# A change to a kernel

A Trainium2 kernel in raw Bass for eight cores. Each change is traced through the code before it is run; then its result is given, and at the end why.

## The inputs

From the reference program:

~~~python
kernel_name = 'mk_hybrid_d1_jaxref_1024_317c5b'
~~~

The reference program's inputs, by name, type and shape, before any split over the cores:

~~~text
L0_attn_a_x: float32 [8, 2048, 1024]
L0_attn_a_q_proj_weight: float32 [1024, 1024]
L0_attn_a_k_proj_weight: float32 [1024, 1024]
L0_attn_a_v_proj_weight: float32 [1024, 1024]
L0_attn_a_o_proj_weight: float32 [1024, 1024]
L0_attn_b_Wq: float32 [1024, 1024]
L0_attn_b_Wv: float32 [1024, 1024]
L0_attn_b_Wg: float32 [1024, 1024]
L0_attn_b_Wo: float32 [1024, 1024]
L0_attn_b_beta: float32 [16]
L0_attn_b_ln_gamma: float32 [1024]
L0_attn_b_ln_beta: float32 [1024]
L0_ffn_gw1: float32 [256, 1024]
L0_ffn_gb1: float32 [256]
L0_ffn_gw2: float32 [8, 256]
L0_ffn_gb2: float32 [8]
L0_ffn_qWm: float32 [1024, 1024]
L0_ffn_qU: float32 [8, 1024, 16]
L0_ffn_qS: float32 [8, 16]
L0_ffn_qV: float32 [8, 16, 1024]
L0_ffn_qb: float32 [1024]
L0_ffn_kWm: float32 [1024, 1024]
L0_ffn_kU: float32 [8, 1024, 16]
L0_ffn_kS: float32 [8, 16]
L0_ffn_kV: float32 [8, 16, 1024]
L0_ffn_kb: float32 [1024]
L0_ffn_vWm: float32 [1024, 1024]
L0_ffn_vU: float32 [8, 1024, 16]
L0_ffn_vS: float32 [8, 16]
L0_ffn_vV: float32 [8, 16, 1024]
L0_ffn_vb: float32 [1024]
L0_ffn_oWm: float32 [1024, 1024]
L0_ffn_oU: float32 [8, 1024, 16]
L0_ffn_oS: float32 [8, 16]
L0_ffn_oV: float32 [8, 16, 1024]
L0_ffn_ob: float32 [1024]
~~~

## The kernel

This version passes the check below. Parts that the changes do not touch are left out, as marked.

~~~python
import numpy as np
import ml_dtypes
import concourse.bass as bass
import concourse.mybir as mybir
from concourse.bass_utils import run_bass_kernel_spmd
F32 = mybir.dt.float32
BF16 = mybir.dt.bfloat16
AF = mybir.ActivationFunctionType
ALU = mybir.AluOpType
AX = mybir.AxisListType
D = 1024
T = 2048
ND = 8
NT = 16
NP = 8
DH = 64
CH = 512
# ... lines 18 to 20 left out
FFN = ("f1", "f2")
# ... lines 22 to 24 left out
    if L not in FFN:
        return t + 3
    return t + 3 if t <= 7 else t + 6
class Grp:
    def __init__(self, kind, L, args, n, w, by="v", source=None):
        self.kind, self.L, self.args = kind, L, args
        self.n, self.w, self.by, self.source = n, w, by, source
        self.done_k = None
        self.f = self.rel = self.bank = None
        self.before = None
# ... lines 35 to 37 left out
        self.tiles = []
        self.pv = self.dn = None
class Att:
    def __init__(self, L, h, p, n):
        self.L, self.h, self.p = L, h, p
        self.n = n
        self.gi = None
class Plan:
    def __init__(self):
        self.steps = []
        self.at = {}
# ... lines 49 to 52 left out
        self.banks = [7]
        self.turn = 0
# ... lines 55 to 58 left out
    def step(self, *a):
        self.steps.append(a)
    def count(self, name, key=None, n=1):
# ... lines 62 to 87 left out
    def advance(self):
        self.tick += 1
        self.flush(upto=self.tick)
    def begin(self, grp):
        bank = self.banks[self.turn % len(self.banks)]
        self.turn += 1
        grp.bank = bank
        grp.before = self.bank_user.get(bank)
        self.bank_user[bank] = grp
        self.nf += 1
        grp.f = self.nf
        self.at[("f", grp.kind, grp.L) + grp.args] = grp.f
    def atoms(self, grp, i0, i1):
        if i0 == 0:
            if grp.kind == "T":
                self.flush(key=("ln", grp.L, grp.args[0]))
            self.begin(grp)
            if grp.kind == "O" and grp.args[1] == 0:
                self.ob(grp.L, grp.args[0] + 1)
        self.step("F", grp, i0, i1)
        if i1 == grp.n:
            if grp.by == "v":
                self.nv += 1
                grp.rel = self.nv
                self.at[("v", grp.kind, grp.L) + grp.args] = grp.rel
            else:
                self.na += 1
                grp.rel = self.na
                self.at[("a", grp.kind, grp.L) + grp.args] = grp.rel
            self.step("fe", grp)
            self.after(grp)
    def after(self, grp):
        L, k, a = grp.L, grp.kind, grp.args
# ... lines 121 to 129 left out
        elif k == "O" and a[1] == 1:
            t = a[0]
            self.step("xs", L, t)
            if L != "f2":
# ... lines 134 to 144 stand in the diff
        if self.raws[L]:
            self.step("rl", L, self.raws[L].pop(0), "evicted", rel)
    def xl(self, L, t):
        self.step("xl", L, t)
    def ob(self, L, t):
        if L in FFN and t < NT:
# ... lines 151 to 161 left out
    def dense(self, items):
        for it in items:
            if isinstance(it, Grp):
                self.atoms(it, 0, it.n)
                self.advance()
            else:
                self.do(it)
# ... lines 169 to 172 left out
def build_plan():
    P = Plan()
    def o_items(L, tiles, by="v"):
        out = []
        for i, t in enumerate(tiles):
# ... lines 178 to 180 left out
            if L != "f2" and i > 1:
                out.append(Grp("T", L, (tiles[i - 2],), ND, 0.35, by))
            out.append(Grp("O", L, (t, 1), ND, 1.0))
        if L != "f2":
            out += [Grp("T", L, (x,), ND, 0.35, by) for x in tiles[-2:]]
# ... lines 186 to 192 stand in the diff
        out = []
        ek, eq = [], []
        if L in FFN:
            if k_ch and p + 1 < NP:
                ek = [Grp("EK", L, (p + 1, i), 4, 0.35) for i in range(2)]
            nh, np_ = (h, p + 1) if p + 1 < NP else (h + 1, 0)
            if nh < 2:
                eq = [Grp("EQ", L, (nh, np_, i), 4, 0.35) for i in range(2)]
        elif (h, p) != (1, NP - 1):
            nx = (h, p + 1) if p + 1 < NP else (1, 0)
            out += [("wl", L, "K") + nx, ("wl", L, "Q") + nx]
        ks = [Grp("K", L, (p, ch), ND, 1.0) for ch in k_ch]
        qs = [Grp("Q", L, (h, p, cl), ND, 1.0) for cl in range(2)]
        nk = [Grp("NK", L, (p, ch // 2), 2, 1.0, source=ks[2 * i + 1]) for i, ch in enumerate(k_ch[::2])]
        nq = Grp("NQ", L, (h, p), 2, 1.0, source=qs[1])
        for g in nk + [nq]:
            P.at[("nid", g.kind, L) + g.args] = len(P.norms)
            P.norms.append(g)
        if len(ks) == 4:
            out += ks[:3] + [nk[0], ks[3]] + ek[:1] + [qs[0]] + ek[1:] + [nk[1], qs[1], nq] + eq
        elif len(ks) == 2:
            out += ks + [qs[0], nk[0], qs[1], nq]
        else:
            out += qs + [nq] + eq
        return out
# ... lines 218 to 229 left out
    P.do = do
    def needs(g):
        k, L, a = g.kind, g.L, g.args
# ... lines 233 to 254 left out
    def attention(L, h, jobs):
        P.banks, P.turn = [7], 0
# ... lines 257 to 283 left out
        for items, by in jobs:
# ... lines 285 to 296 left out
        def ready(e, k):
            it, early = e[0], e[2]
# ... lines 299 to 303 left out
        def run(e, k, a1):
            nonlocal cur, ai, done_w, credit
            it = e[0]
# ... lines 307 to 330 left out
        def fill(k):
# ... lines 332 to 342 left out
            it = e[0]
# ... lines 344 to 351 left out
        def close(c):
            P.nd += 1
            for x in pend:
                x.dn = P.nd
            P.step("D", list(pend))
# ... lines 357 to 364 stand in the diff
            P.step("ge", c.g, c)
            P.count("cx", ("cx", L, h, c.g.p))
            for i in range(18):
# ... lines 368 to 396 left out
        P.flush(key="gn")
        overdue(len(cyc))
        for st in rest:
# ... lines 400 to 409 left out
    P.banks, P.turn = [7, 0, 1, 2, 3], 0
# ... lines 411 to 419 left out
    P.do = do_x
    kq = {(g.kind,) + g.args: g for g in kq_items("a", 0, 0, (0, 1)) if isinstance(g, Grp)}
    items = [("norm", 0), ("norm", 1)]
# ... lines 423 to 432 left out
    P.flush(upto=P.tick + 5)
# ... lines 434 to 442 left out
    for p in range(2, NP):
# ... lines 444 to 447 left out
        jobs.append((x, p))
    jobs.append((late[NT - 1] + kq_items("a", 1, 0, (2, 3)), NP))
    attention("a", 0, jobs)
    P.flush(upto=P.tick + 5)
# ... lines 452 to 459 stand in the diff
            P.atoms(g, ND - 1, ND)
            P.advance()
        P.dense(its[4:])
        P.flush(upto=P.tick + 5)
# ... lines 464 to 472 stand in the diff
        P.raws[L] = seq
        if L == "f2":
            f_pre(L)
        P.step("f_load", L, P.ncy, P.nd)
        P.count("lr", ("lr", L))
        P.count("gl", ("gl", L))
        if L == "f1":
            tail("a")
# ... lines 481 to 506 stand in the diff
        for p in range(1, NP):
            jobs.append((kq_items(L, 0, p, (0, 1, 2, 3)), p))
        jobs.append((kq_items(L, 1, 0, ()), NP))
        attention(L, 0, jobs)
        P.flush(upto=P.tick + 5)
        second_half(L, ())
        P.flush(upto=P.tick + 5)
    def b_layer():
# ... lines 515 to 517 left out
        P.banks, P.turn = [7, 0, 1, 2, 3, 4, 5, 6], 0
# ... lines 519 to 521 left out
        for c in range(4):
            o, late = {}, []
            if c >= 1:
                its = o_items("b", list(range(4 * c - 4, 4 * c - c // 3)))
# ... lines 526 to 530 left out
            for d in range(ND):
                P.dense([Grp("bv", "b", (c, d), ND, 1.0), Grp("bq", "b", (c, d), ND, 1.0), ("ysq", c, d)])
                if c >= 1 and d < 2:
                    bap(c - 1, 6 + d)
                P.dense(o.get(d, []))
# ... lines 536 to 543 stand in the diff
                P.count("bz", ("bz", c, d))
                if d % 2:
                    P.count("bzg", ("bzg", c, d))
# ... lines 547 to 549 left out
                    bap(c, d - 2)
                if d % 2 and late:
                    P.dense([late.pop(0)])
# ... lines 553 to 559 stand in the diff
    tail("f2")
    return P
def _mk_consts():
# ... lines 563 to 577 left out
class Eng:
# ... lines 579 to 581 left out
    def wait_ge(self, sem, v):
        if v and v > self.seen.get(sem.name, 0):
            self.seen[sem.name] = v
            self.e.wait_ge(sem, v)
def build_program():
    nc = bass.Bass("TRN2", target_bir_lowering=False)
    P = build_plan()
    at = P.at
    dr = {}
    def din(name, shape, dtype=F32):
        dr[name] = nc.dram_tensor(name, shape, dtype, kind="ExternalInput")
    din("xin", [T, D])
    for w in ("aWv", "aWo", "fWv", "fWo", "bWo"):
        din(w, [D, D])
# ... lines 596 to 602 stand in the diff
    din("fbk", [128, 8])
    din("fbv", [128, D])
    din("fbo", [128, D])
    din("gw1", [128, ND * 256])
# ... lines 607 to 616 left out
    dr["y"] = nc.dram_tensor("y", [T, D], F32, kind="ExternalOutput")
    dr["Xs"] = nc.dram_tensor("Xs", [T, D], F32, kind="Internal")
# ... lines 619 to 622 left out
    KT = sb("KT", [128, 16384], BF16)
    VT = sb("VT", [128, 16384], BF16)
    W1 = sb("W1", [128, 8192], BF16)
# ... lines 626 to 649 left out
    def misc(n):
        a = MISC[:, mo[0]:mo[0] + n]
        mo[0] += n
        return a
    RING = [misc(1024) for _ in range(NRING)]
    QT = [misc(1024) for _ in range(2)]
    KS = misc(1024)
    QS = misc(1024)
    RAWB = [misc(2048) for _ in range(2)]
# ... lines 659 to 673 stand in the diff
    YQ = [MISC[:, 8192 + d * 512:8192 + (d + 1) * 512] for d in range(ND)]
    ST = [MISC[:, 12288 + i * 1024:12288 + (i + 1) * 1024].bitcast(F32) for i in range(2)]
    BM = [MISC[:, 14336 + i * 1024:14336 + (i + 1) * 1024].bitcast(F32) for i in range(4)]
    Z1 = [MISC[:, 18432 + i * 1024:18432 + (i + 1) * 1024].bitcast(F32) for i in range(2)] + PVF
# ... lines 678 to 680 left out
    PSD = [nc.alloc_psum_tensor(f"psd{i}", [128, 1024], F32) for i in range(2)]
    PSX = [nc.alloc_psum_tensor(f"psx{i}", [128, 512], F32) for i in range(4)]
    BK = [PSD[0][:, 0:512], PSD[0][:, 512:1024], PSD[1][:, 0:512], PSD[1][:, 512:1024],
# ... lines 684 to 689 left out
    def xt(L, dt, t0, n):
        return xcol(ARENA[L][0], dt, t0, n)
# ... lines 692 to 709 left out
    sem = nc.alloc_semaphore
    sSC, sPV, sDN, sFL = sem("t_score"), sem("t_pv"), sem("t_den"), sem("t_grp")
    aEX, aGE, aYQ, aGT, aBS = (sem("s_exp"), sem("s_grp"),
                                         sem("s_ysq"), sem("s_gate"), sem("s_bst"))
    vFE, vGE, vCX, vLN, vXN, vPR, vGT, vBS, vBA, vSF = (
        sem("v_grp"), sem("v_pvout"), sem("v_ctx"), sem("v_stat"), sem("v_xn"), sem("v_pool"),
        sem("v_gate"), sem("v_bst"), sem("v_bap"), sem("v_self"))
# ... lines 717 to 728 stand in the diff
    gNG, gRS, gSF = sem("g_guard"), sem("g_rstd"), sem("g_self")
    aLM = sem("s_lam")
    aSF = sem("s_self")
# ... lines 732 to 737 left out
    for st in P.steps:
        if st[0] == "xl":
            s_ = slot(st[1], st[2])
            n["xl"][s_] += 16
            dv[("xl", st[1], st[2])] = n["xl"][s_]
        elif st[0] == "xs":
            s_ = slot(st[1], st[2])
            n["xs"][s_] += 16
# ... lines 746 to 767 stand in the diff
        if s_ < 2:
            return RAW[s_]
# ... lines 770 to 776 stand in the diff
        return ARE[ARENA[L][1]][:, 8192 + 3 * 2048:16384].bitcast(F32)
    NGV, NGA = 16, 3
    def gate_v(L, n_):
        return (at[("gate", L)] - 1) * NGV + n_
    with nc.Block("main") as blk:
        @blk.tensor
        def _(t_):
            t = Eng(t_)
            mm = t_.matmul
            gates = [0]
            def operands(g):
                L, a, k = g.L, g.args, g.kind
                if g.before is not None:
                    if g.before.by == "v":
# ... lines 791 to 797 stand in the diff
                    for tt in range(hi + 1):
                        if ("v", "T", prev, tt) in at:
                            t.wait_ge(vFE, at[("v", "T", prev, tt)])
                        else:
                            t.wait_ge(aGE, at[("a", "T", prev, tt)])
                if k in ("NK", "NQ", "bs"):
                    t.wait_ge(dCO, NCO)
                if k == "V":
# ... lines 806 to 812 stand in the diff
                        key = ("v", e, L, a[0], 1) if k == "K" else ("v", e, L, a[0], a[1], 1)
                        t.wait_ge(vFE, at[key])
                    else:
                        h = (a[1] // 2) if k == "K" else a[0]
                        p = a[0] if k == "K" else a[1]
                        n_ = at[("wl", L, k, h, p)]
                        t.wait_ge(dWL[k][(n_ - 1) % 2], 16 * ((n_ - 1) // 2 + 1))
                elif k == "NK":
# ... lines 821 to 829 stand in the diff
                elif k == "O":
                    if L == "b":
                        t.wait_ge(dWL["O"], 32)
                    else:
                        t.wait_ge(vCX, at[("cx", L, a[0] // 8, NP - 2)])
                        if L == "a":
                            t.wait_ge(dWL["O"], 16)
                        else:
                            t.wait_ge(vFE, at[("v", "EO", L, 7, 1)])
# ... lines 839 to 841 left out
                elif k == "bs":
                    if a[1] == 0:
                        t.wait_ge(vFE, at[("v", "bq", "b", a[0], 7)])
                    else:
                        t.wait_ge(aYQ, 8 * a[0] + 8)
            def atom(g, i):
                L, a, k, o = g.L, g.args, g.kind, BK[g.bank]
# ... lines 849 to 856 stand in the diff
                    return mm(o, w[:, i * 128:(i + 1) * 128], xt(L, i, ch * CH, CH), start=st, stop=sp)
                if k == "Q":
                    h, p, cl = a
                    w = QS if L in FFN else QS2[(at[("wl", L, "Q", h, p)] - 1) % 2]
                    return mm(o, w[:, i * 128:(i + 1) * 128],
                              xt(L, i, h * 1024 + cl * CH, CH), start=st, stop=sp)
# ... lines 863 to 872 stand in the diff
                    p = a[0] if k == "EK" else a[1]
                    b = 4 * a[-1] + i
                    return mm(o[:, i * 128:(i + 1) * 128], LVT[x][:, b * 128:(b + 1) * 128],
# ... lines 876 to 888 left out
                if k == "bs":
                    c, w = a
                    src = YB[c % 2][i] if w == 0 else YQ[i]
                    return mm(o, ONES[:], src, start=st, stop=sp)
            for st in P.steps:
                if st[0] == "F":
# ... lines 895 to 897 left out
                    for i in range(st[2], st[3]):
                        if g.kind in ("bv", "bq", "bg") and g.args[0] == 0 and i == 0:
                            if g.kind == "bg":
                                t.wait_ge(dBG, 16 * ND)
                            else:
# ... lines 903 to 908 stand in the diff
                    if st[3] == g.n:
                        ins.then_inc(sFL, 1)
                elif st[0] == "att_on":
                    t.wait_ge(vFE, st[1])
                    t.wait_ge(aGE, st[2])
                elif st[0] == "att_off":
                    t.wait_ge(aEX, st[1])
                    t.wait_ge(vFE, st[2])
                elif st[0] == "b_begin":
                    t.wait_ge(vCX, at[("cx", "f1", 1, NP - 1)])
                elif st[0] == "S":
# ... lines 920 to 922 left out
                    t.wait_ge(vFE, at[("v", "Q", L, h, p, 1)])
                    t.wait_ge(vFE, at[("v", "K", L, p, c.tk // 4)])
# ... lines 925 to 934 left out
                elif st[0] == "PV":
                    c = st[1]
                    g = c.g
                    if c.tk == 0:
                        t.wait_ge(vFE, max(at[("v", "V", g.L, m, j)]
                                           for m in range(g.n) for j in range(2)))
                    va = VT[:, c.tk * 1024 + g.p * 128:c.tk * 1024 + (g.p + 1) * 128]
                    for (cl, s, msk, ti) in c.tiles:
                        if c.tk == 0 and g.gi > 1:
                            t.wait_ge(vGE, 3 * (g.gi - 1) - 2 + cl)
# ... lines 945 to 953 left out
                    ins.then_inc(sPV, 1)
                elif st[0] == "D":
                    if st[1][0].tk == 0 and st[1][0].g.gi > 1:
                        t.wait_ge(vGE, 3 * (st[1][0].g.gi - 1))
                    for c in st[1]:
                        g = c.g
                        for (cl, s, _, ti) in c.tiles:
                            r = RING[(ti - 1) % NRING]
                            lastk = c.tk == g.n - 1 - (4 if (g.L == "a" and cl == 0) else 0)
                            for hd in range(2):
                                q0 = 64 * cl + 32 * hd
                                ins = mm(DENB[q0:q0 + 32, s:CH], ONES[:, 0:32],
# ... lines 966 to 978 stand in the diff
                    for dt in range(ND):
                        o = BK[4][:, 16 + dt:17 + dt]
                        mm(o, ACC[src][:, dt * 128:(dt + 1) * 128], ONESF[:], start=True, stop=False)
                        mm(o, xn(src, NT - 2)[:, dt * 128:(dt + 1) * 128], ONES[:, 0:1],
                           start=False, stop=False)
# ... lines 984 to 995 stand in the diff
                                 GW2[:, i * 8:(i + 1) * 8], start=(i == 0), stop=(i == 1))
                    ins.then_inc(sGA, 1)
                    gates[0] += 1
        @blk.scalar
        def _(s_):
# ... lines 1001 to 1003 left out
            s_.dma_start(IDENTB[:], dr["IDENTB"][:]).then_inc(dID, 16)
            for dst, name in consts:
                s_.dma_start(dst, dr[name][:]).then_inc(dCO, 16)
            s.wait_ge(dCO, NCO)
            for st in P.steps:
                if st[0] == "E":
# ... lines 1010 to 1014 left out
                    for (cl, q0, _, ti) in c.tiles:
                        s.wait_ge(sSC, ti)
                        if ti > NRING:
                            o = at[("tile", ti - NRING)]
                            s.wait_ge(sPV, o.pv)
# ... lines 1020 to 1024 left out
                elif st[0] == "fe" and st[1].by == "a":
                    g = st[1]
                    L, a = g.L, g.args
                    s.wait_ge(sFL, g.f)
                    if g.kind == "T":
                        nx = NEXT[L]
                        src = BK[g.bank].bitcast(BF16).rearrange("p (a n) -> p a n", a=ND)
                        o = (a[0] // 8) * 8192 + (a[0] % 8) * 128
# ... lines 1033 to 1038 stand in the diff
                            s.wait_ge(vBA, at[("ba", c - 2, d)])
                        s_.activation(GT[c % 2][d], BK[g.bank], AF.Silu).then_inc(aGE, 1)
                elif st[0] == "b_begin":
                    s_.activation(LAM[:], BETA, AF.Sigmoid).then_inc(aLM, 1)
                elif st[0] == "ysq":
                    _, c, d = st
                    s.wait_ge(vFE, at[("v", "bq", "b", c, d)])
                    if c >= 1:
                        s.wait_ge(sFL, at[("f", "bs", "b", c - 1, 1)])
                    s_.activation(YQ[d], YB[c % 2][d], AF.Square).then_inc(aYQ, 1)
                elif st[0] == "bz":
                    _, c, d = st
# ... lines 1051 to 1056 left out
                elif st[0] == "bst":
                    c = st[1]
                    s.wait_ge(vBS, 2 * c + 1)
                    s_.activation(BM[1], BM[1], AF.Ln, bias=EPSC).then_inc(aSF, 1)
                    nself[0] += 1
                    s.wait_ge(aSF, nself[0])
                    s_.activation(BM[2], BM[1], AF.Exp, scale=-0.5).then_inc(aBS, 1)
                elif st[0] == "gate":
# ... lines 1065 to 1069 left out
                    s.wait_ge(vGT, gates[0] * NGV + 4)
                    s_.activation(SM[:, 32:40], SM[:, 16:24], AF.Exp, bias=SM[:, 31:32]).then_inc(aGT, 1)
                    gates[0] += 1
        @blk.vector
        def _(v_):
# ... lines 1075 to 1086 left out
            for st in P.steps:
                if st[0] == "att_on":
                    v.wait_ge(dCO, NCO)
                if st[0] == "fe" and st[1].by == "v":
                    g = st[1]
                    L, a, k, o = g.L, g.args, g.kind, BK[g.bank]
                    v.wait_ge(sFL, g.f)
# ... lines 1094 to 1121 left out
                            join()
                            ins = v_.tensor_tensor(KMX[:, p:p + 1], KMX[:, p:p + 1], KMX[:, 13:14],
                                                   ALU.max)
                    elif k == "NQ":
# ... lines 1126 to 1134 stand in the diff
                    elif k in ("EK", "EQ"):
                        i = a[-1]
                        h, p = (0, a[0]) if k == "EK" else (a[0], a[1])
                        key = (L, (k[1], h, p))
                        v.wait_ge(dRW[rawslot[key]], rawval[key])
# ... lines 1140 to 1149 left out
                    elif k == "T":
                        nx = NEXT[L]
                        src = o.bitcast(BF16).rearrange("p (a n) -> p a n", a=ND)
# ... lines 1153 to 1165 left out
                    elif k == "bq":
                        c, d = a
                        v.wait_ge(vFE, at[("v", "bv", "b", c, d)])
                        if c >= 2:
                            v.wait_ge(sFL, at[("f", "bs", "b", c - 2, 0)])
# ... lines 1171 to 1208 left out
                elif st[0] == "ln1":
                    _, L, tt = st
# ... lines 1211 to 1220 left out
                elif st[0] == "ln2":
                    _, L, tt = st
# ... lines 1223 to 1230 left out
                elif st[0] == "bz" and st[2] % 2 == 0:
                    _, c, d = st
                    n_ = at[("bz", c, d)]
# ... lines 1234 to 1248 left out
                elif st[0] == "bap":
                    _, c, d = st
# ... lines 1251 to 1260 left out
                elif st[0] == "gate":
# ... lines 1262 to 1264 left out
                    def gi_(ins):
                        nv_[0] += 1
                        ins.then_inc(vGT, 1)
                    def gj():
                        v.wait_ge(vGT, nv_[0])
# ... lines 1270 to 1292 left out
                    for i, x in ((2, "v"), (1, "k"), (0, "q")):
                        key = (L, "U" + x)
                        v.wait_ge(dRW[rawslot[key]], rawval[key])
                        gi_(v_.tensor_scalar(LU[x], raw(key), SM[:, 60 + i:61 + i], None, ALU.mult))
                    gates[0] += 1
                elif st[0] == "o_load" and st[1] in FFN:
# ... lines 1299 to 1305 stand in the diff
            g = Eng(g_)
            n_self = 2
            g_.memset(PWR[:, 0:1], -0.5).then_inc(gSF, 1)
            g_.memset(PWR[:, 1:2], 0.5).then_inc(gSF, 1)
            g.wait_ge(gSF, n_self)
            for st in P.steps:
                if st[0] == "rs":
                    _, L, tt = st
# ... lines 1314 to 1320 left out
                elif st[0] == "pr":
                    _, L, tt = st
# ... lines 1323 to 1329 left out
                elif st[0] == "bz" and st[2] % 2:
                    _, c, d = st
                    n_ = at[("bz", c, d)]
                    g.wait_ge(vBS, 2 * c + 2)
                    if n_ > 4:
                        g.wait_ge(vBA, n_ - 4)
                    z = Z1[d % 4]
                    n_self += 1
                    g_.tensor_mul(z, YB[c % 2][d], BM[2]).then_inc(gSF, 1)
                    g.wait_ge(gSF, n_self)
                    g_.tensor_sub(z, z, BM[3]).then_inc(gZ, 1)
                elif st[0] == "neg":
                    _, L, h, q, grp = st
# ... lines 1343 to 1354 left out
                if st[0] == "wl":
                    _, L, x, h, p = st[1]
# ... lines 1357 to 1368 left out
                    else:
                        n_ = at[st[1]]
                        if n_ > 2:
                            h2, p2 = divmod(n_ - 3, NP)
                            if x == "K":
                                g.wait_ge(sFL, at[("f", "K", "a", p2, 2 * h2 + 1)])
                            else:
                                g.wait_ge(sFL, at[("f", "Q", "a", h2, p2, 1)])
                        dst = (KS2 if x == "K" else QS2)[(n_ - 1) % 2]
                        g_.dma_start(dst, dr["aWk" if x == "K" else "aWq"][p]
                                     ).then_inc(dWL[x][(n_ - 1) % 2], 16)
                elif st[0] == "sq":
                    _, L, x = st[:3]
                    if x == "K":
                        p, ch = st[3:]
                        nid, i = at[("nid", "NK", L, p, ch // 2)], ch % 2
                        src = KT[:, p * 2048 + ch * CH:p * 2048 + (ch + 1) * CH]
                        g.wait_ge(vFE, at[("v", "K", L, p, ch)])
                    else:
                        h, p, cl = st[3:]
                        nid, i = at[("nid", "NQ", L, h, p)], cl
                        src = QT[at[("att", L, h, p)] % 2][:, cl * CH:(cl + 1) * CH]
                        g.wait_ge(vFE, at[("v", "Q", L, h, p, cl)])
                    if nid >= 2:
                        g.wait_ge(sFL, P.norms[nid - 2].f)
                    o = (nid % 2) * 1024 + i * CH
                    g_.tensor_mul(SQ[:, o:o + CH], src, src).then_inc(gSQ, 1)
# ... lines 1396 to 1403 left out
                elif st[0] == "ob":
                    _, L, tt = st
                    g.wait_ge(dCO, NCO)
                    g.wait_ge(dXL[slot(L, tt)], dv[("xl", L, tt)])
                    g_.tensor_add(xo(L, tt), xo(L, tt), OB).then_inc(gOB, 1)
                elif st[0] == "f_load":
                    L = st[1]
# ... lines 1411 to 1426 stand in the diff
                    x = "bv" if q < 4 else "bq"
                    for d in range(2 * (q % 4), 2 * (q % 4) + 2):
                        g_.dma_start(BW[x][:, d * 1024:(d + 1) * 1024],
                                     dr["bW" + x[1]][d]).then_inc(dBW[d], 16)
                elif st[0] == "b_load":
                    g.wait_ge(sPV, st[1])
# ... lines 1433 to 1437 left out
        def _(p_):
            p = Eng(p_)
            for st in P.steps:
                if st[0] == "xl":
                    _, L, tt = st
# ... lines 1443 to 1445 left out
                    else:
                        if L == "b":
                            p.wait_ge(sFL, at[("f", "bg", "b", 1, 7)] if tt >= 8 else at[("f", "bv", "b", 0, 0)])
                        else:
                            p.wait_ge(sFL, at[("base", L)])
# ... lines 1451 to 1455 left out
                        if slot(L, tt) >= 3:
                            p.wait_ge(sFL, at[("f", "Q", L, 1, NP - 1, 1)])
                        if L == "b" and tt < 3:
                            for t0 in (11, 12, 13):
                                p.wait_ge(dXS[slot("f1", t0)], dv[("xs", "f1", t0)])
                                p.wait_ge(vXN, at[("ln2", "f1", t0)])
# ... lines 1462 to 1466 left out
                elif st[0] == "xs":
                    _, L, tt = st
                    p.wait_ge(vFE, at[("v", "O", L, tt, 1)])
                    p_.dma_start(dr[DST[L]][tt * 128:(tt + 1) * 128, :], xo(L, tt)
                                 ).then_inc(dXS[slot(L, tt)], 16)
                elif st[0] == "f_load":
                    L = st[1]
                    p.wait_ge(sPV, st[2])
                    p.wait_ge(sDN, st[3])
                    if L == "f2":
                        p.wait_ge(sFL, at[("f", "bq", "b", 3, 7)])
                    p_.dma_start(GW1, dr["gw1"][:]).then_inc(dGL, 16)
                elif st[0] == "vb":
                    _, L, done = st
                    p.wait_ge(sFL, at[done])
                    p_.dma_start(vbias(L), dr["fbv"][:]).then_inc(dGL, 16)
                elif st[0] == "rl":
# ... lines 1484 to 1491 stand in the diff
                            p.wait_ge(vFE, at[("v", "bq", "b", 3, 7)])
                    else:
# ... lines 1494 to 1501 stand in the diff
                        src = dr["fW" + key[0].lower()][key[2]]
                    s_ = rawslot[(L, key)]
                    p_.dma_start(rawplace(L, s_), src).then_inc(dRW[s_], 16)
# ... lines 1505 to 1507 left out
def host_inputs(inp):
    c = np.ascontiguousarray
    def a(name):
        return np.asarray(inp[name], dtype=np.float32)
# ... lines 1512 to 1520 left out
    d["fWk"] = slices(a("L0_ffn_kWm"))
    d["fWq"] = slices(a("L0_ffn_qWm"))
    d["bWo"] = c(a("L0_attn_b_Wo").T)
# ... lines 1524 to 1531 stand in the diff
    d["fbv"] = c(np.tile(a("L0_ffn_vb").reshape(1, D), (128, 1)))
    d["fbo"] = c(np.tile(a("L0_ffn_ob").reshape(1, D), (128, 1)))
    d["gw1"] = c(a("L0_ffn_gw1").T.reshape(8, 128, 256).transpose(1, 0, 2).reshape(128, 2048))
# ... lines 1535 to 1553 left out
~~~

## The check

Each version is built for the chip and then run in the instruction-level simulator with its race detector on. The run must end, and the outputs must be finite and agree with the reference within bounds. A version can fail by a data race, a semaphore race, a deadlock, NaN or inf, wrong values, a read of memory that it has not written, or a refusal by the build. The simulator fills memory that was never written with NaN and refuses most reads of bytes that still belong to an earlier tile.

## Change 1, to the kernel above

~~~diff
--- before.py
+++ after.py
@@ -134,11 +134,8 @@
                 self.norm(L, t)
             else:
                 self.load_next(L, t)
-        elif k == "EV" and a[1] == 1:
-            if a[0] >= 6:
-                self.raw_next(L, grp.rel)
-            elif a[0] >= 1:
-                self.step("rl", L, ("O", a[0] - 1), "evicted", grp.rel)
+        elif k == "EO" and a[1] == 1 and a[0] < 2:
+            self.step("rl", L, ("O", a[0] + 6), "evicted", grp.rel)
         elif k in ("EK", "EQ") and a[-1] == 1:
             self.raw_next(L, grp.rel)
     def raw_next(self, L, rel):
@@ -186,7 +183,7 @@
         return out
     def f_pre(L):
         done = ("f", "Q", "a", 1, NP - 1, 1) if L == "f1" else ("f", "bg", "b", 3, 7)
-        for key in ("Uv", "Uk", "Uq", ("V", 6), ("V", 7)):
+        for key in ("Uv", "Uk", "Uq", ("K", 0, 0), ("Q", 0, 0)):
             P.step("rl", L, key, "projected", done)
         P.step("vb", L, done)
     def kq_items(L, h, p, k_ch):
@@ -357,8 +354,8 @@
             pend.clear()
             if not c.last:
                 return
-            if h == 1 and L == "a" and c.g.p < 6:
-                P.step("rl", "f1", ("V", c.g.p), "scored", c.pv)
+            if h == 1 and L == "a" and c.g.p < 4:
+                P.step("vw", "f1", c.g.p, c.pv)
             if h == 1 and L == "f1":
                 P.step("bw", c.g.p, c.pv)
             P.flush(key="gn")
@@ -452,8 +449,11 @@
     do(("wl", "a", "O", 0, 0))
     second_half("a", (2, 3))
     P.flush(upto=P.tick + 5)
-    def o_dense(L, tiles):
+    def o_dense(L, tiles, xv=None):
         its = o_items(L, tiles, "a")
+        if xv:
+            x = [Grp("XV", xv, (c,), ND, 1.0, "a") for c in range(3)]
+            its = its[:-2] + [x[0], its[-2], x[1], x[2], its[-1]]
         for g in its[:4]:
             P.atoms(g, 0, ND - 1)
         for g in its[:4]:
@@ -464,9 +464,9 @@
     def tail(L):
         P.banks, P.turn = [7, 0, 1, 2, 3], 0
         P.step("att_off", P.nt, P.nv)
-        o_dense(L, list(range(8, NT)))
+        o_dense(L, list(range(8, NT)), "f1" if L == "a" else None)
     def ffn(L):
-        seq = [x for p in range(NP) for x in (("K", 0, p), ("Q", 0, p))] + [("Q", 1, 0), ("Q", 1, 1)]
+        seq = [x for p in range(1, NP) for x in (("K", 0, p), ("Q", 0, p))] + [("Q", 1, 0), ("Q", 1, 1)]
         for p in range(1, NP):
             if p + 1 < NP:
                 seq.append(("Q", 1, p + 1))
@@ -481,26 +481,34 @@
         else:
             b_tail()
         P.count("gate", ("gate", L))
-        P.step("gate", L, P.nv, P.na, P.ng)
-        P.step("rl", L, "Uo", "gate", 13)
-        P.step("rl", L, ("O", 5), "gate", 14)
-        P.step("rl", L, ("O", 6), "gate", 15)
-        P.dense([Grp("EV", L, (blk, j), 1, 1.0) for blk in range(ND) for j in range(2)])
+        vs = [Grp("V", L, (m, j), ND + 1, 1.0) for m in range(NT) for j in range(2)]
+        P.step("gt", L, 1, P.nv, P.na, P.ng)
+        P.dense([Grp("XV", L, (3,), ND, 1.0, "a")])
+        P.step("gate", L)
+        P.step("gt", L, 2)
+        for g in vs[:2]:
+            P.atoms(g, 0, ND)
+        P.step("gt", L, 3)
+        for g in vs[2:5]:
+            P.atoms(g, 0, ND)
+        for key, n in ((("O", 0), 1), (("O", 1), 2), (("O", 2), 2), ("Uo", 13), (("O", 3), 14), (("O", 4), 15)):
+            P.step("rl", L, key, "gate", n)
+        for g in vs[:5]:
+            P.atoms(g, ND, ND + 1)
+            P.advance()
+        P.dense([Grp("EK", L, (0, i), 4, 0.35) for i in range(2)])
+        P.dense([Grp("EQ", L, (0, 0, i), 4, 0.35) for i in range(2)])
+        P.dense(vs[5:10])
         P.count("ol", ("ol", L))
         P.step("o_load", L)
-        P.step("rl", L, ("O", 7), "gate", 16)
+        P.step("rl", L, ("O", 5), "gate", 16)
         items = []
-        items += [Grp("EK", L, (0, i), 4, 0.35) for i in range(2)]
-        items += [Grp("EQ", L, (0, 0, i), 4, 0.35) for i in range(2)]
-        for m in range(NT):
-            items += [Grp("V", L, (m, j), ND, 1.0) for j in range(2)]
         eo = [[Grp("EO", L, (blk, j), 1, 1.0) for j in range(2)] for blk in range(ND)]
-        for it in kq_items(L, 0, 0, (0, 1, 2, 3)):
-            items.append(it)
-            if it.kind in ("K", "Q") and eo:
+        for i, g in enumerate(vs[10:]):
+            items.append(g)
+            if i >= 6 and i % 2 == 0:
                 items += eo.pop(0)
-        for x in eo:
-            items += x
+        items += kq_items(L, 0, 0, (0, 1, 2, 3))
         P.dense(items)
         P.flush(upto=P.tick + 5)
         jobs = []
@@ -536,8 +544,8 @@
             if c == 0:
                 P.step("o_load", "b")
             if c == 3:
-                for blk in range(6):
-                    P.step("rl", "f2", ("V", blk), "projected", ("f", "bq", "b", 3, 7))
+                for q in range(4):
+                    P.step("vw", "f2", q, None)
             P.dense([Grp("bs", "b", (c, 0), ND, 1.0), Grp("bs", "b", (c, 1), ND, 1.0)])
             P.step("bst", c)
             for d in range(ND):
@@ -553,7 +561,7 @@
         bap(3, 6)
         bap(3, 7)
     def b_tail():
-        o_dense("b", list(range(11, NT)))
+        o_dense("b", list(range(11, NT)), "f2")
     ffn("f1")
     b_layer()
     ffn("f2")
@@ -596,7 +604,7 @@
     for w in ("aWk", "aWq", "fWk", "fWq", "bWq", "bWv", "bWg"):
         din(w, [NP, 128, D])
     for x in "qkvo":
-        din(f"fVT{x}", [128, D])
+        din(f"fV{x}", [128, D])
         din(f"fU{x}", [128, D])
     din("fS", [128, 4])
     din("fbq", [128, 8])
@@ -659,15 +667,19 @@
     RAW = [a.bitcast(F32) for a in RAWB]
     LVT = {x: misc(1024) for x in "kqv"}
     LU = {x: misc(1024) for x in "kqv"}
-    LVT["o"], LU["o"] = LVT["v"], LU["v"]
+    LVT["o"] = LVT["v"]
     SQ = misc(2048)
     DN = misc(1024).bitcast(F32)
-    PVF = [misc(1024).bitcast(F32) for _ in range(2)]
+    PVB16 = [misc(1024) for _ in range(2)]
+    PVF = [a.bitcast(F32) for a in PVB16]
+    LU["o"] = PVB16[0]
     RB = [misc(1024).bitcast(F32) for _ in range(2)]
     OB = misc(2048).bitcast(F32)
     KS2 = [KS, RAWB[0][:, 0:1024]]
     QS2 = [QS, RAWB[1][:, 0:1024]]
     GW1 = KT[:, 12288:16384].bitcast(F32)
+    VW = KT[:, 0:8192]
+    PX = KT[:, 8192:10240]
     ACC = {"a": MISC[:, 17408:19456].bitcast(F32), "b": MISC[:, 20480:22528].bitcast(F32)}
     YB = [[MISC[:, i * 4096 + d * 512:i * 4096 + (d + 1) * 512] for d in range(ND)]
           for i in range(2)]
@@ -717,12 +729,13 @@
     gMK, gSQ, gOB = sem("g_mask"), sem("g_sq"), sem("g_ob")
     dXL = [sem(f"d_xl{i}") for i in range(6)]
     dXS = [sem(f"d_xs{i}") for i in range(6)]
-    dRW = [sem(f"d_raw{i}") for i in range(11)]
+    dRW = [sem(f"d_raw{i}") for i in range(8)]
     dWL = {"V": [sem("d_wv0"), sem("d_wv1")], "O": sem("d_wo"), "K": [sem("d_wk0"), sem("d_wk1")],
            "Q": [sem("d_wq0"), sem("d_wq1")]}
     dCO, dLR, dOL, dGL = sem("d_const"), sem("d_lr"), sem("d_ol"), sem("d_gl")
     dID = sem("d_ident")
     dBG = sem("d_bg")
+    dVW = sem("d_vw")
     dBW = [sem(f"d_bw{d}") for d in range(ND)]
     sGA = sem("t_gate")
     gPR, gZ, aZ, vZ = sem("g_pool"), sem("g_z"), sem("s_z"), sem("v_z")
@@ -746,22 +759,20 @@
             dv[("xs", st[1], st[2])] = n["xs"][s_]
     xs_end = n["xs"]
     rawslot, rawval = {}, {}
-    cntr = [0] * 11
-    places = {"Uv": 2, "Uk": 3, "Uq": 4, "Uo": 2, ("V", 6): 0, ("V", 7): 1}
-    places.update({("V", b): 5 + b for b in range(6)})
-    places.update({("O", b): 6 + b for b in range(5)})
-    places.update({("O", 5): 3, ("O", 6): 4, ("O", 7): 2})
+    cntr = [0] * 8
+    places = {"Uv": 2, "Uk": 3, "Uq": 4, "Uo": 2}
+    places.update({("O", b): s_ for b, s_ in enumerate((5, 6, 7, 3, 4, 2, 5, 6))})
     turn = 0
     for st in P.steps:
         if st[0] == "rl":
             key = (st[1], st[2])
+            if st[2] == ("K", 0, 0):
+                turn = 0
             if st[2] in places:
                 s_ = places[st[2]]
             else:
                 s_ = turn % 2
                 turn += 1
-            if st[2] == ("V", 6):
-                turn = 0
             cntr[s_] += 16
             rawslot[key], rawval[key] = s_, cntr[s_]
     def rawplace(L, s_):
@@ -770,7 +781,7 @@
         if s_ < 5:
             o = 8192 + (s_ - 2) * 2048
             return ARE[ARENA[L][1]][:, o:o + 2048].bitcast(F32)
-        return KT[:, (s_ - 5) * 2048:(s_ - 4) * 2048].bitcast(F32)
+        return KT[:, s_ * 2048:(s_ + 1) * 2048].bitcast(F32)
     def raw(key):
         return rawplace(key[0], rawslot[key])
     def vbias(L):
@@ -791,7 +802,7 @@
                         t.wait_ge(vFE, g.before.rel)
                     else:
                         t.wait_ge(aGE, g.before.rel)
-                if k in ("V", "K", "Q", "bv", "bq", "bg"):
+                if k in ("V", "XV", "K", "Q", "bv", "bq", "bg"):
                     prev = {"a": "x", "f1": "a", "b": "f1", "f2": "b"}[L]
                     hi = {"V": lambda: a[0], "K": lambda: 4 * a[1] + 3,
                           "Q": lambda: 8 * a[0] + 4 * a[2] + 3}.get(k, lambda: 4 * a[0] + 3)()
@@ -806,7 +817,9 @@
                     if L == "a":
                         t.wait_ge(dWL["V"][a[1]], 16)
                     else:
-                        t.wait_ge(vFE, at[("v", "EV", L, 7, 1)])
+                        t.wait_ge(dVW, 64 * at[("gate", L)])
+                elif k == "XV":
+                    t.wait_ge(dLR, 48 * at[("lr", L)])
                 elif k in ("K", "Q"):
                     if L in FFN:
                         e = "E" + k
@@ -821,9 +834,9 @@
                     t.wait_ge(gSQ, at[("sqk", L, a[0], 2 * a[1] + 1)])
                 elif k == "NQ":
                     t.wait_ge(gSQ, at[("sqq", L, a[0], a[1], 1)])
-                elif k in ("EV", "EK", "EQ"):
+                elif k in ("EK", "EQ"):
                     t.wait_ge(dLR, 48 * at[("lr", L)])
-                    t.wait_ge(vGT, gate_v(L, {"EV": 13, "EK": 14, "EQ": 15}[k]))
+                    t.wait_ge(vGT, gate_v(L, {"EK": 14, "EQ": 15}[k]))
                 elif k == "EO":
                     t.wait_ge(dOL, 16 * at[("ol", L)])
                     t.wait_ge(vGT, gate_v(L, 16))
@@ -849,8 +862,11 @@
                 st, sp = i == 0, i == g.n - 1
                 if k == "V":
                     m, j = a
+                    if i == ND:
+                        return mm(o, PX[:, m * 128:(m + 1) * 128], LU["v"][:, j * 512:(j + 1) * 512],
+                                  start=st, stop=sp)
                     return mm(o, xt(L, i, m * 128, 128),
-                              W1[:, i * 1024 + j * 512:i * 1024 + (j + 1) * 512], start=st, stop=sp)
+                              (VW if L in FFN else W1)[:, i * 1024 + j * 512:i * 1024 + (j + 1) * 512], start=st, stop=sp)
                 if k == "K":
                     p, ch = a
                     w = KS if L in FFN else KS2[(at[("wl", L, "K", ch // 2, p)] - 1) % 2]
@@ -863,10 +879,12 @@
                 if k in ("NK", "NQ"):
                     b = (at[("nid", k, L) + a] % 2) * 1024 + i * CH
                     return mm(o, ONES[:], SQ[:, b:b + CH], start=st, stop=sp)
-                if k == "EV" or k == "EO":
+                if k == "XV":
+                    return mm(o, LVT["v"][:, i * 128:(i + 1) * 128], xt(L, i, a[0] * CH, CH),
+                              start=st, stop=sp)
+                if k == "EO":
                     b, j = a
-                    x = "v" if k == "EV" else "o"
-                    return mm(o, LVT[x][:, b * 128:(b + 1) * 128], LU[x][:, j * 512:(j + 1) * 512],
+                    return mm(o, LVT["o"][:, b * 128:(b + 1) * 128], LU["o"][:, j * 512:(j + 1) * 512],
                               start=st, stop=sp)
                 if k == "EK" or k == "EQ":
                     x = "k" if k == "EK" else "q"
@@ -903,6 +921,9 @@
                                 t.wait_ge(dBW[g.args[1]], 32)
                         if g.kind == "O" and g.L == "b":
                             t.wait_ge(vBA, at[("ba", g.args[0] // 4, i)])
+                        elif g.kind == "V" and i == ND:
+                            t.wait_ge(aGE, at[("a", "XV", g.L, g.args[0] // 4)])
+                            t.wait_ge(vGT, gate_v(g.L, 13))
                         elif g.kind == "O" and i == ND - 1:
                             t.wait_ge(vCX, at[("cx", g.L, g.args[0] // 8, NP - 1)])
                         ins = atom(g, i)
@@ -966,13 +987,13 @@
                                          r[:, hd * CH + s:(hd + 1) * CH],
                                          start=(c.tk == 0), stop=lastk, tile_position=(0, q0))
                     ins.then_inc(sDN, 1)
-                elif st[0] == "gate":
+                elif st[0] == "gt" and st[2] == 1:
                     L = st[1]
                     src = "a" if L == "f1" else "b"
                     t.wait_ge(dGL, 32 * at[("gl", L)])
-                    t.wait_ge(vFE, st[2])
-                    t.wait_ge(aGE, st[3])
-                    t.wait_ge(vGE, 3 * st[4])
+                    t.wait_ge(vFE, st[3])
+                    t.wait_ge(aGE, st[4])
+                    t.wait_ge(vGE, 3 * st[5])
                     t.wait_ge(vSF, 2)
                     t.wait_ge(gPR, at[("pr", src, NT - 3)])
                     t.wait_ge(vXN, at[("ln2", src, NT - 1)])
@@ -984,12 +1005,14 @@
                         ins = mm(o, xn(src, NT - 1)[:, dt * 128:(dt + 1) * 128], ONES[:, 0:1],
                                  start=False, stop=True)
                     ins.then_inc(sGA, 1)
+                elif st[0] == "gt" and st[2] == 2:
                     t.wait_ge(vGT, gates[0] * NGV + 1)
                     for i in range(2):
                         for dt in range(ND):
                             ins = mm(BK[4][:, i:i + 1], GW1[:, dt * 256 + i * 128:dt * 256 + (i + 1) * 128],
                                      SM[:, dt:dt + 1], start=(dt == 0), stop=(dt == ND - 1))
                     ins.then_inc(sGA, 1)
+                elif st[0] == "gt":
                     t.wait_ge(aGT, gates[0] * NGA + 2)
                     for i in range(2):
                         ins = mm(BK[5][:, 0:8], SM[:, 8 + i:9 + i].broadcast_to([128, 128]),
@@ -1033,6 +1056,8 @@
                         dst = ARE[ARENA[nx][0]][:, (a[0] // 8) * 8192:(a[0] // 8 + 1) * 8192].rearrange(
                             "p (a n) -> p a n", a=ND)[:, :, (a[0] % 8) * 128:(a[0] % 8 + 1) * 128]
                         s_.copy(dst, src).then_inc(aGE, 1)
+                    elif g.kind == "XV":
+                        s_.copy(PX[:, a[0] * CH:(a[0] + 1) * CH], BK[g.bank]).then_inc(aGE, 1)
                     elif g.kind == "bg":
                         c, d = a
                         if c >= 2:
@@ -1126,9 +1151,9 @@
                         h, p = a
                         col = 16 + (at[("att", L, h, p)] - 1) % 16
                         ins = v_.reduce_max(KMX[:, col:col + 1], o, AX.X)
-                    elif k in ("EV", "EO"):
+                    elif k == "EO":
                         b, j = a
-                        key = (L, ("V" if k == "EV" else "O", b))
+                        key = (L, ("O", b))
                         v.wait_ge(dRW[rawslot[key]], rawval[key])
                         ins = v_.tensor_add(W1[:, b * 1024 + j * 512:b * 1024 + (j + 1) * 512], o,
                                             raw(key)[:, j * 512:(j + 1) * 512])
@@ -1299,7 +1324,6 @@
                     L = st[1]
                     key = (L, "Uo")
                     v.wait_ge(dRW[rawslot[key]], rawval[key])
-                    v.wait_ge(sFL, at[("f", "EV", L, 7, 1)])
                     v_.tensor_scalar(LU["o"], raw(key), SM[:, 63:64], None, ALU.mult).then_inc(vGT, 1)
         @blk.gpsimd
         def _(g_):
@@ -1411,16 +1435,25 @@
                     if L == "f2":
                         g.wait_ge(vBA, at[("ba", 3, 7)])
                     for x in "vkq":
-                        g_.dma_start(LVT[x], dr[f"fVT{x}"][:]).then_inc(dLR, 16)
+                        g_.dma_start(LVT[x], dr[f"fV{x}"][:]).then_inc(dLR, 16)
                 elif st[0] == "o_load" and st[1] in FFN:
                     L = st[1]
-                    g.wait_ge(sFL, at[("f", "EV", L, ND - 1, 1)])
-                    g_.dma_start(LVT["o"], dr["fVTo"][:]).then_inc(dOL, 16)
+                    g.wait_ge(sFL, at[("f", "XV", L, 3)])
+                    g_.dma_start(LVT["o"], dr["fVo"][:]).then_inc(dOL, 16)
                 elif st[0] == "o_load":
                     g.wait_ge(sFL, at[("f", "O", "f1", NT - 1, 1)])
                     g_.dma_start(W1[:].rearrange("q (i j) -> q i j", i=ND),
                                  dr["bWo"][:].rearrange("(i q) j -> q i j", q=128)
                                  ).then_inc(dWL["O"], 16)
+                elif st[0] == "vw":
+                    _, L, q, pv = st
+                    if L == "f1":
+                        g.wait_ge(sPV, pv)
+                    else:
+                        g.wait_ge(sFL, at[("f", "bv", "b", 3, 7)])
+                    g_.dma_start(VW[:, q * 2048:(q + 1) * 2048].rearrange("q (i j) -> q i j", i=2),
+                                 dr["fWv"][q * 256:(q + 1) * 256, :].rearrange("(i q) j -> q i j", q=128)
+                                 ).then_inc(dVW, 16)
                 elif st[0] == "bw":
                     _, q, pv = st
                     g.wait_ge(sPV, pv)
@@ -1484,8 +1517,6 @@
                     _, L, key, why, n_ = st
                     if why == "gate":
                         p.wait_ge(vGT, gate_v(L, n_))
-                    elif why == "scored":
-                        p.wait_ge(sPV, n_)
                     elif why == "projected":
                         p.wait_ge(sFL, at[n_])
                         if L == "f2":
@@ -1494,8 +1525,6 @@
                         p.wait_ge(vFE, n_)
                     if key[0] == "U":
                         src = dr["f" + key][:]
-                    elif key[0] == "V":
-                        src = dr["fWv"][key[1] * 128:(key[1] + 1) * 128, :]
                     elif key[0] == "O":
                         src = dr["fWo"][key[1] * 128:(key[1] + 1) * 128, :]
                     else:
@@ -1524,8 +1553,9 @@
     for x in "qvg":
         d["bW" + x] = slices(a("L0_attn_b_W" + x))
     for x in "qkvo":
-        d[f"fVT{x}"] = c(a(f"L0_ffn_{x}V").reshape(128, D))
+        d[f"fV{x}"] = c(a(f"L0_ffn_{x}V").reshape(128, D))
         d[f"fU{x}"] = c(a(f"L0_ffn_{x}U").transpose(0, 2, 1).reshape(128, D))
+    d["fVv"] = c(d["fVv"].reshape(128, 8, 128).transpose(2, 1, 0).reshape(128, D))
     d["fS"] = c(np.stack([a(f"L0_ffn_{x}S").reshape(128) for x in "qkvo"], axis=1))
     d["fbq"] = c(a("L0_ffn_qb").reshape(8, 128).T)
     d["fbk"] = c(a("L0_ffn_kb").reshape(8, 128).T)
~~~

### Trace

1. Hunks in order.
- `after`: the EV branch goes; EO(0,1) and EO(1,1) now request raw O6 and O7.
- `f_pre`: raw V6 and V7 become K(0,0) and Q(0,0).
- `close`: raw V loads become `vw` steps for p<4.
- `o_dense`/`tail`: XV groups 0..2 are inserted before the last T groups.
- `seq` starts at p=1.
- `ffn`: the gate is split into `gt` 1/2/3, V groups have nine atoms, and EK/EQ/EO move.
- `b_layer`: four `vw` steps.
- Inputs are renamed; `LU["o"]` becomes `PVB16[0]`; `VW`=KT[0:8192], `PX`=KT[8192:10240].
- `dRW` shrinks to 8, `dVW` is new, and `places` and `rawplace` are changed.
- PE, scalar, vector, gpsimd, sync and host code follow these.

2. Algebra. Formerly W1 held fWv + VᵀU. Now x·fWv takes atoms 0..7, and atom 8 adds PXᵀ·LU. For XV atom i the stationary operand must be [input p, rank r] of block i. The host does `reshape(128, 8, 128).transpose(2, 1, 0)`: (r,i,p) becomes (p,i,r), so column i*128+r on partition p is V[r, i*128+p]. XV outputs [rank, 512 tokens]; `PX[:, m*128:(m+1)*128]` is [rank, 128 tokens] and `LU["v"]` is [rank, out]. The gate scale is per rank and is already in LU. Shapes and sums agree. `st` holds at i=0 and `sp` at i=8, since n=9. Layer a keeps n=ND, so i==ND never occurs there.

3. VW load. q=0 fills KT[0:2048] from fWv rows 0..255 with i=0,1, matching atom offset i*1024; q=3 fills 6144:8192 with i=6,7. The fp32 to bf16 cast is issued from gpsimd. The Trainium skill's page on DMA allows a cast only on SWDGE, and this is that path. The DMA increments `dVW` by 16, four times per layer. The V wait is `64 * at[("gate", L)]`: 64 for f1 and 128 for f2, each the full total, so no partial count can stand in for a missing load.

4. Is KT free at that time? For f1, `g.wait_ge(sPV, pv)` with p=q comes after the last PV of pair q, whose scores preceded it. The earlier gpsimd squares of that K went through the NK wait on `gSQ`. For f2, KT[0:8192] should be the bv weights: the `bw` step with q<4 loads bv columns 2q and 2q+1 once pair q is finished. The wait is on ("f","bv","b",3,7), the last bv group. The BW definition is left out, but these lines agree with it. Could gpsimd block on `vw` and starve PE? The PV it waits for stands earlier in the common step list, and everything that PV needs from gpsimd stands earlier still. No cycle there.

5. XV ordering. For a, `its` ends O(15,1), T14, T15; after insertion it is XV0, T14, XV1, XV2, T15. XV2 waits for T up to 4*2+3=11, already issued. XV3 comes after `gt` 1 and waits for T15. In b the tiles are 11..15 and T11 is issued at i=2, before XV2. Every waited T precedes its XV. `dLR` is raised by `f_load`, which is emitted before the XV groups in both layers, and f2 reaches 96.

6. PX. The scalar copy waits `sFL` at the XV, so earlier PE reads of KT[8192:10240] (K pair 4, or bq d=0,1) are complete. The reader waits `aGE` at ("a","XV",L,m//4): m=0 takes XV0, m=15 takes XV3. K pair 4 overwrites PX only in the later attention jobs, after every V group. K pair 0 overwrites VW only after `kq_items`, now behind all 32 V groups.

7. Open PSUM groups. vs[0..4] are open together over banks [7,0,1,2,3]: five consecutive turns give five distinct banks. The gate uses banks 4 and 5, untouched. Each opening waits for its bank's previous eviction, none of which depends on a later group. `gates[0]` rises only in `gt` 3, so the bases in `gt` 2 and 3 match. `gt` 2 waits vGT+1 and `gt` 3 waits aGT+2, with the vector and scalar gate step in front of both in list order. The lines that unpack the shortened `gate` tuple are left out, so nothing is rested on them.

8. Raw slots. O0..O7 map to 5,6,7,3,4,2,5,6. Slot 5 is 10240:12288, past PX and before GW1. Slots 6 and 7 cover GW1 (12288:16384), so O1 and O2 must follow the hidden-layer matmuls. They wait for vGT count 2. Count 1 supplies SM[0:8] to those matmuls; is count 2 behind them? The vector lines are left out. The printed facts are that the exponent waits for count 4 and that `gt` 3 needs aGT count 2, which fits count 2 being the logit step. No printed line contradicts it; this remains the riskiest unseen point. O3 goes to slot 3 after 14 (Uk used), O4 to slot 4 after 15 (Uq used), Uo to slot 2 after 13, O5 to slot 2 after 16. O6 and O7 wait for EO(0,1) and EO(1,1) evictions.

9. Sync queue order: O0, O1, O2, Uo, O3, O4, then K(0,1) after EK(0,1), Q(0,1), O5, O6, O7. K(0,1) needs EK(0,1), fed by K(0,0) from `f_pre`. O5 needs vector's LU["o"], fed by Uo issued earlier. EO(6) needs O6, issued after EO(0,1). No load waits on one behind it. Slots 0 and 1 alternate: K(0,0) resets `turn` and takes 0, Q(0,0) takes 1, K(0,1) takes 0 just after EK frees it. `seq` lacks exactly the two that EV used to pop.

10. EO count: vs[10:] has 22 members; pops occur at i=6,8,...,20, eight times for eight blocks. None is lost, and `pop(0)` never meets an empty list. EO writes W1, last read by the O groups of the previous layer; V no longer reads it.

11. LU["o"] in PVF[0]. The removed EV wait guarded the old alias with LU["v"]; the separate buffer needs none. In b, Z1[2] is this buffer, used for d=2 and 6, the even branch on vector, and finished before the tail. The next attention writes PVF only after its first PV, behind every EO on PE. LVT["o"] still aliases LVT["v"]; its load waits for XV3, the last reader.

12. EK and EQ run ahead of most V groups. They write KS and QS, whose previous readers are complete through `sFL`, and they read LU k and q under counts 14 and 15. `fVk` and `fVq` keep the untransposed form those groups need.

13. Weighing: no printed line yields a fault. The riskiest new access is the O1/O2 DMA over GW1, held by `p.wait_ge(vGT, gate_v(L, n_))` with n=2; next is PX, closed by the `aGE` wait before atom 8. The forecast is that this version will pass, with the unseen gate lines as the remaining doubt.

Verdict before the run: it passes the check (chance of passing: 82 in 100).

### Result

The version failed with a data race.

~~~text
PsumBankConflict: PSUM bank conflict (core 0): Activation READ(psx0) and the earlier PE WRITE(psx0) both use PSUM bank 4, partitions 0-31, and nothing orders them: the earlier instruction is PE instruction #9170 and engine Activation is only synchronized with PE instructions through #9154.
Prior Instruction I-11056 :  PE Matmult out=[dt.float32@psx0_set:[[512, 128], [1, 512]]] in=[dt.bfloat16@KT_set+7680:[[16384, 128], [1, 512]], dt.bfloat16@XB_set+7168:[[16384, 128], [1, 128]]] start_tensor_calc=False stop_tensor_calc=False tile_size=(128, 128) tile_position=(0, 0) 
Current Instruction I-18953 : ACT Activation out=[dt.float32@SM_set+8:[[96, 128], [1, 1]]] in=[dt.float32@psx0_set:[[512, 128], [1, 1]], dt.float32@CST_set+16:[[64, 128], [1, 1]], 0.00048828125, 0] func=ActivationFunctionType.Relu  update:S[s_gate]++1
~~~

## Trying a fix

The message sets a Relu read of psx0, bank 4, against PE #9170, while Activation has waited only through #9154. KT+7680 is VW block 7, column 512, and XB+7168 fits token tile 0, so #9170 is atom 7 of V(0,1). The gap of sixteen is V(0,0) and V(0,1), eight atoms each, issued after `gt` 2. Step 7 gives both layers the banks [7,0,1,2,3], but only `tail` sets them. `b_layer` sets all eight and `b_tail` keeps them, so in f2 the newly early V groups can take the gate's banks: V(0,1) bank 4, then vs[2] bank 5, where `gt` 3 writes. Formerly EV waited for count 13. A repair can keep these groups off banks 4 and 5; `b_tail` is the place matching `tail`.

~~~diff
--- before.py
+++ after.py
@@ -562,4 +562,5 @@
         bap(3, 7)
     def b_tail():
+        P.banks, P.turn = [7, 0, 1, 2, 3], 0
         o_dense("b", list(range(11, NT)), "f2")
     ffn("f1")
~~~

With five banks from `b_tail` on, XV3 and the early V groups of f2 never touch banks 4 and 5, and `gt` 1 already waits for every older eviction there. Five consecutive turns still give vs[0..4] distinct banks, and `bank_user` carries the earlier users over. `o_dense` holds four groups open, as it does in layer a. A second fault peculiar to f2 may still be hidden, in buffers whose lines are left out; a pass is likely. Chance of passing: 83 in 100.

The patched version passed the check.

The pass confirms that resetting the rotation in `b_tail` removes the reported conflict and that nothing else fails in this check; it says nothing of a chip, where the patched version was not run. The patch cures the fault and gives up three banks from `b_tail` until f2's attention, where `attention` sets its own list. "only `tail` sets them" is too narrow: `build_plan` also sets "P.banks, P.turn = [7, 0, 1, 2, 3], 0" before layer a.

## Why change 1 failed

A bank that the rotation hands out is guarded by its earlier `Grp` alone; the gate's scalar and vector readers are no `Grp`. Before the change the `gate_v` wait of EV kept the next groups behind those readers. The rule is in the message and on the Trainium skill's PSUM page, which reports a hardware error and wrong reads. A chip is exposed to the same fault, depending on timing; V can also overwrite the hidden values first.

The trace in hindsight. Step 7 failed: "vs[0..4] are open together over banks [7,0,1,2,3] ... The gate uses banks 4 and 5, untouched." The list set in `tail` was taken for both layers. In the failing version the `else` branch calls `b_tail()`, whose only line is `o_dense("b", list(range(11, NT)), "f2")`. Following `P.banks` from `b_layer` into f2 would have put 4 and 5 in the rotation.

The step also counted only each bank's previous `Grp` as a user, though `gt` 2 and 3 write `BK[4]` and `BK[5]` outside `bank_user`.

In the passing kernel the eight-bank list was harmless, because PE issued the whole gate as one step and EV came after it and waited for count 13. The change put V inside the gate, where the wait for count 13 stands only before atom 8; no step listed the old wait as protection. Step 13's "no printed line yields a fault" falls with step 7. The unseen gate lines, which it held to be the remaining doubt, were not the cause: the patched version passes with them as they are.

To carry over. When matmul groups move between the stages of a computation that uses fixed PSUM banks, trace the bank rotation in force on every path into that place, for each layer, and check which removed wait kept the new groups behind the fixed banks' readers.
